# A change to a kernel

A Trainium2 kernel in raw Bass. Each change is traced through the code before it is run; then its result is given, and at the end why.

## The inputs

From the reference program:

~~~python
kernel_name = 'mk_seq_preln_d1_jaxref_r8_d2c7a4'
_drawn_inputs = setup_inputs
def setup_inputs(seed: int=0):
    np.random.seed(seed)
    _w = jnp.asarray
    def _L0_attn_setup():
        import jax, jax.numpy as jnp
        import numpy as np
        key = jax.random.key(seed)
        kx, kt = jax.random.split(key)
        b, n, d = (4, 512, 128)
        x = jax.random.normal(kx, (b, n, d), dtype=jnp.float32)
        t = jax.random.normal(kt, (n, d), dtype=jnp.float32)
        return {'x': x, 't': t}
    _L0_attn_in = _L0_attn_setup()
    def _L0_ffn_setup():
        import jax, jax.numpy as jnp
        import numpy as np
        D = 128
        N_EXP = 8
        TOP_K = 1
        key = jax.random.key(seed)
        ks = jax.random.split(key, 7)
        s = 0.02
        return {'x': jax.random.normal(ks[0], (4, 256, D), jnp.float32), 'gate_w': jax.random.normal(ks[1], (D, N_EXP), jnp.float32) * s, 'gate_b': jnp.zeros((N_EXP,), jnp.float32), 'w1': jax.random.normal(ks[2], (N_EXP, D, 4 * D), jnp.float32) * s, 'b1': jnp.zeros((N_EXP, 4 * D), jnp.float32), 'w2': jax.random.normal(ks[3], (N_EXP, 4 * D, D), jnp.float32) * s, 'b2': jnp.zeros((N_EXP, D), jnp.float32)}
    _L0_ffn_in = _L0_ffn_setup()
    _d = {'L0_attn_x': _L0_attn_in['x'], 'L0_attn_t': _L0_attn_in['t'], 'L0_ffn_gate_w': _L0_ffn_in['gate_w'], 'L0_ffn_gate_b': _L0_ffn_in['gate_b'], 'L0_ffn_w1': _L0_ffn_in['w1'], 'L0_ffn_b1': _L0_ffn_in['b1'], 'L0_ffn_w2': _L0_ffn_in['w2'], 'L0_ffn_b2': _L0_ffn_in['b2']}
    _x0 = _d['L0_attn_x']
    _d['L0_attn_x'] = jax.random.normal(jax.random.fold_in(jax.random.key(seed), 1), (4, 512, 128), dtype=_x0.dtype)
    del _x0
    return _d
def setup_inputs(seed=0):
    import zlib
    import numpy as np
    out = dict(_drawn_inputs(seed))
    spreads = {'L0_ffn_gate_b': (0.0, 0.8), 'L0_ffn_b1': (0.0, 0.8), 'L0_ffn_b2': (0.0, 2.0)}
    factors = {'L0_ffn_gate_w': 8.0, 'L0_ffn_w1': 8.0, 'L0_ffn_w2': 8.0}
    for name, (base, spread) in spreads.items():
        noise = np.random.default_rng([zlib.crc32(name.encode()), seed]).standard_normal(out[name].shape)
        drawn = base * np.exp(spread * noise) if base else spread * noise
        out[name] = jnp.asarray(drawn.astype(out[name].dtype))
    for name, factor in factors.items():
        out[name] = (out[name] * factor).astype(out[name].dtype)
    return out
~~~

## The kernel

This version passes the check below.

~~~python
from contextlib import ExitStack
import concourse.bass as bass
from concourse import mybir
P = 128
ALU = mybir.AluOpType
ACT = mybir.ActivationFunctionType
F32 = mybir.dt.float32
I32 = mybir.dt.int32
U32 = mybir.dt.uint32
AX_X = mybir.AxisListType.X
B, N, D = 4, 512, 128
BLK = 2
S = N // BLK // P
KT = N // 2 // P
G = BLK * B * S
NE = 8
FF = 512
C = FF // P
TILES = G + NE - 1
EPS = 1e-5
ROW = D + 4
RSTD, NMR, WGT, TOK = D, D + 1, D + 2, D + 3
REGION = B * N + P
BLANK = NE * REGION
HG = G // BLK
CH = BLK * S
NOB = 4
WARM = 11
ON_ACT = (2, 3, 4, 4)
ON_ACT2 = 2
M_ID, M_RANK, M_ALT, M_PICK, M_CARRY = 0, P, 2 * P, 2 * P + 2, 2 * P + 2 + NE * B
M_IOTA = M_CARRY + NE * (B + 1)
M_REG = M_IOTA + TILES * NE
M_SEED = M_REG + NE
M_COLS = M_SEED + NE
def build(nc, x, taps, gate_w, gate_b, w1, b1, w2, b2, fwd, inv, misc, tok, out):
    with ExitStack() as ctx:
        def sb(name, shape, dt=F32):
            return ctx.enter_context(nc.sbuf_tensor(name, shape, dt))
        def sem(name):
            return ctx.enter_context(nc.semaphore(name))
        x_sb = sb("x_sb", [P, BLK, B, S, D])
        xn = sb("xn", [P, BLK, S, B, D])
        t_sb = sb("t_sb", [P, BLK, S, D])
        fwd_sb = sb("fwd_sb", [P, S, KT, 2, P])
        inv_sb = sb("inv_sb", [P, KT, 2, S, P])
        misc_sb = sb("misc_sb", [P, M_COLS])
        ones_sb = sb("ones_sb", [P, P])
        tok_sb = sb("tok_sb", [P, G], I32)
        gw_sb = sb("gw_sb", [P, NE])
        gb_sb = sb("gb_sb", [P, NE])
        w1_sb = sb("w1_sb", [P, NE, FF])
        w2_sb = sb("w2_sb", [P, NE, C, D])
        b1_sb = sb("b1_sb", [P, NE, C])
        b2_sb = sb("b2_sb", [P, NE, D])
        st = sb("st", [P, G, 6])
        mv = sb("mv", [P, G, 2])
        var = sb("var", [P, G])
        half = sb("half", [P, G])
        rstd = sb("rstd", [P, G])
        nmr = sb("nmr", [P, G])
        ts = sb("ts", [P, KT, BLK, 2, D])
        k0i = sb("k0i", [P, KT, 2, D])
        t_alt = sb("t_alt", [P, KT, 3, D])
        k1r = sb("k1r", [P, KT, D])
        k1i = sb("k1i", [P, KT, 2, D])
        pr = sb("pr", [P, KT, 3, 2, 2, N])
        ya = sb("ya", [P, KT, BLK, 2, N])
        rows = sb("rows", [P, G, ROW])
        xT = sb("xT", [P, G, P])
        df, ex, sc, pos = (sb(n, [P, CH, NE, B]) for n in ("df", "ex", "sc", "pos"))
        oh = sb("oh", [P, CH + 1, NE, 1 + B])
        cum = sb("cum", [P, CH, NE, 1 + B])
        m8 = sb("m8", [P, CH, 4, B])
        free = sb("free", [P, NE])
        cnt = sb("cnt", [P, NE])
        cnti = sb("cnti", [P, 2, NE], I32)
        ends = sb("ends", [P, 3, NE])
        freei = sb("freei", [P, NE], I32)
        slot = sb("slot", [P, G], U32)
        cmp = sb("cmp", [P, 3, TILES, NE])
        ecnt = sb("ecnt", [P, 2, TILES])
        eidx = sb("eidx", [P, TILES], I32)
        tfirst = sb("tfirst", [P, TILES], I32)
        blank = sb("blank", [P, ROW])
        xs = sb("xs", [P, TILES, ROW])
        xsn = sb("xsn", [P, 4, D])
        xsT = sb("xsT", [P, 4, P])
        wst = sb("wst", [P, 4, C, P])
        hT = sb("hT", [P, 2, C, P])
        yb = sb("yb", [P, 2, D])
        ob = sb("ob", [P, NOB, D])
        ib = sb("ib", [P, NOB, 1], U32)
        warm = sb("warm", [P, 2])
        ps = ctx.enter_context(nc.psum_tensor("ps", [P, 8, 512], F32))
        scratch = nc.dram_tensor("scratch", [BLANK + P, ROW], F32)
        x_in = [[sem(f"x_in{k}{h}") for h in range(2)] for k in range(BLK)]
        t_in, fwd_in, inv_in, misc_in, tok_in = (sem(n) for n in ("t_in", "fwd_in", "inv_in", "misc_in", "tok_in"))
        gate_in, w1_in, w2_in, b1_in, b2_in = (sem(n) for n in ("gate_in", "w1_in", "w2_in", "b1_in", "b2_in"))
        dve_step = sem("dve_step")
        pool_step = sem("pool_step")
        ones_set = sem("ones_set")
        half_set = sem("half_set")
        blank_set, blank_out = sem("blank_set"), sem("blank_out")
        free_row, bn_done, seeded = sem("free_row"), sem("bn_done"), sem("seeded")
        var_done, rstd_done, nmr_done = sem("var_done"), sem("rstd_done"), sem("nmr_done")
        xn_act, xn_dve = sem("xn_act"), sem("xn_dve")
        t_spec, t_copied, k0_done, alt_done, k1_done = (sem(n) for n in ("t_spec", "t_copied", "k0_done", "alt_done", "k1_done"))
        x_spec, prods, y_conv = sem("x_spec"), sem("prods"), sem("y_conv")
        y_spec = [sem(f"y_spec{kt}") for kt in range(KT)]
        sums = sem("sums")
        tok_set = sem("tok_set")
        xt_psum, xt_done, logits = sem("xt_psum"), sem("xt_done"), sem("logits")
        df_done, ex_done, oh_done, cum_done, ranked = (sem(n) for n in ("df_done", "ex_done", "oh_done", "cum_done", "ranked"))
        free_done, blanks_out, tfirst_done = sem("free_done"), sem("blanks_out"), sem("tfirst_done")
        eidx_done, slot_done, rows_out = sem("eidx_done"), sem("slot_done"), sem("rows_out")
        xs_in = [sem(f"xs_in{n}") for n in range(TILES)]
        xsn_done, xsT_psum, xsT_done = sem("xsn_done"), sem("xsT_psum"), sem("xsT_done")
        wst_done, h_psum, h_done = sem("wst_done"), sem("h_psum"), sem("h_done")
        y_psum, yb_done, o_done = sem("y_psum"), sem("yb_done"), sem("o_done")
        o_out = [sem(f"o_out{n}") for n in range(NOB)]
        xng = xn.rearrange("p k s b d -> p (k s b) d")
        ident = misc_sb[:, M_ID:M_ID + P]
        rank_w = misc_sb[:, M_RANK:M_RANK + P]
        alt, nalt = misc_sb[:, M_ALT:M_ALT + 1], misc_sb[:, M_ALT + 1:M_ALT + 2]
        pick = misc_sb[:, M_PICK:M_PICK + NE * B]
        carry = misc_sb[:, M_CARRY:M_IOTA]
        iota = misc_sb[0:1, M_IOTA:M_REG].rearrange("p (t e) -> p t e", e=NE)
        region = misc_sb[:, M_REG:M_SEED]
        seed = misc_sb[:, M_SEED:M_COLS]
        lg_ps = [ps[:, c, 0:NE * B] for c in range(CH)]
        rank_ps = [ps[:, c, NE * B:2 * NE * B] for c in range(CH)]
        free_ps = ps[:, 0, 2 * NE * B:2 * NE * B + NE]
        def x_group(g):
            k, s, b = g // HG, g // B % S, g % B
            return x_sb[:, k, b, s, :]
        def load_groups(n):
            return [n // 2 * HG + s * B + n % 2 * 2 + b for s in range(S) for b in range(2)]
        def x_normalized(eng, n):
            eng.wait_ge(xn_act, sum(ON_ACT[:n]))
            eng.wait_ge(xn_dve, sum(4 - a for a in ON_ACT[:n]))
        def halves(a, k, h):
            return a.rearrange("p (k s h b) -> p k h s b", k=BLK, s=S, h=2)[:, k, h]
        def flat(a):
            return a.rearrange("p e g -> p (e g)")
        def by_group(a):
            return a.rearrange("p e g -> p g e")
        def all_e(a):
            return a.unsqueeze(1).to_broadcast([P, NE, B])
        def blank_tails(eng, experts):
            eng.wait_ge(free_done, 1)
            for e in experts:
                r = eng.value_load(freei[0:1, e:e + 1], min_val=0, max_val=BLANK - P)
                eng.dma_start(scratch[bass.ds(r, P), :], blank[:]).then_inc(blanks_out, 16)
        block = ctx.enter_context(nc.Block())
        @block.sync
        def _(sp):
            xv = x.rearrange("b (k p s) d -> k p b (s d)", k=BLK, s=S)
            def load_x(k, h):
                sp.dma_start(x_sb[:, k, 2 * h:2 * h + 2].rearrange("p b s d -> p b (s d)"),
                             xv[k, :, 2 * h:2 * h + 2, :]).then_inc(x_in[k][h], 16)
            load_x(0, 0)
            sp.dma_start(fwd_sb.rearrange("p a b c d -> p (a b c d)"), fwd).then_inc(fwd_in, 16)
            load_x(0, 1)
            load_x(1, 0)
            load_x(1, 1)
            sp.dma_start(inv_sb.rearrange("p a b c d -> p (a b c d)"), inv).then_inc(inv_in, 16)
            sp.dma_start(tok_sb[:], tok).then_inc(tok_in, 16)
            sp.dma_start(gw_sb[:], gate_w).then_inc(gate_in, 16)
            sp.dma_start(gb_sb[0:1, :], gate_b.partition_broadcast(1)).then_inc(gate_in, 16)
            sp.dma_start(b1_sb[:], b1.rearrange("e (p c) -> p e c", c=C)).then_inc(b1_in, 16)
            sp.dma_start(b2_sb.rearrange("p e d -> p (e d)"),
                          b2.rearrange("e d -> (e d)").partition_broadcast(P)).then_inc(b2_in, 16)
            sp.dma_start(w1_sb[:], w1.rearrange("e d f -> d e f")).then_inc(w1_in, 16)
            sp.dma_start(w2_sb.rearrange("p e c d -> p e (c d)"),
                         w2.rearrange("e (p c) d -> p e (c d)", c=C)).then_inc(w2_in, 16)
            sp.wait_ge(blank_set, 2)
            sp.dma_start(scratch[BLANK:BLANK + P, :], blank[:]).then_inc(blanks_out, 16)
            blank_tails(sp, range(0, NE, 2))
            sp.wait_ge(tfirst_done, 1)
            sp.wait_ge(blanks_out, 16 * (NE + 1))
            sp.wait_ge(rows_out, 16 * G)
            for t in range(TILES):
                r = sp.value_load(tfirst[0:1, t:t + 1], min_val=0, max_val=BLANK)
                sp.dma_start(xs[:, t, :], scratch[bass.ds(r, P), :]).then_inc(xs_in[t], 16)
        @block.scalar
        def _(act):
            act.dma_start(t_sb.rearrange("p k s d -> p k (s d)"),
                          taps.rearrange("(k p s) d -> p k (s d)", k=BLK, s=S)).then_inc(t_in, 16)
            act.dma_start(misc_sb[:], misc).then_inc(misc_in, 16)
            act.wait_ge(half_set, 1)
            nc.scalar.activation(warm[:, 1:2], half[:, 0:1], ACT.Identity)
            def normalize(src, g, scale, bias):
                nc.scalar.activation(xng[:, g, :], src, ACT.Identity, bias=bias, scale=scale).then_inc(xn_act, 1)
            for n in range(2 * BLK):
                act.wait_ge(nmr_done, n + 1)
                for g in load_groups(n)[:ON_ACT[n]]:
                    normalize(x_group(g), g, rstd[:, g:g + 1], nmr[:, g:g + 1])
                if n == 1:
                    for kt in range(KT):
                        act.wait_ge(t_spec, kt + 1)
                        nc.scalar.activation(ts[:, kt].rearrange("p k r d -> p (k r d)"), ps[:, 6 + kt, :],
                                             ACT.Copy).then_inc(t_copied, 1)
                    for kt in range(KT):
                        act.wait_ge(t_copied, kt + 1)
                        nc.scalar.activation(k0i[:, kt, 0, :], ts[:, kt, 0, 1, :], ACT.Copy, scale=-1.0).then_inc(k0_done, 1)
                        nc.scalar.activation(k0i[:, kt, 1, :], ts[:, kt, 0, 1, :], ACT.Copy).then_inc(k0_done, 1)
                    act.wait_ge(misc_in, 16)
                    for kt in range(KT):
                        nc.scalar.activation(t_alt[:, kt, 0:2, :], ts[:, kt, 0], ACT.Copy, scale=alt).then_inc(alt_done, 1)
                        nc.scalar.activation(t_alt[:, kt, 2, :], ts[:, kt, 0, 0, :], ACT.Copy, scale=nalt).then_inc(alt_done, 1)
            def gate_exp(c):
                act.wait_ge(df_done, c + 1)
                nc.scalar.activation(flat(ex[:, c]), flat(df[:, c]), ACT.Exp).then_inc(ex_done, 1)
            act.wait_ge(x_spec, 3 * BLK * KT)
            for c in range(CH):
                act.wait_ge(nmr_done, 2 * BLK + c + 1)
                for g in range(B * c, B * c + ON_ACT2):
                    normalize(rows[:, g, 0:D], g, rows[:, g, RSTD:RSTD + 1], rows[:, g, NMR:NMR + 1])
                if c >= 1:
                    gate_exp(c - 1)
                act.wait_ge(xt_psum, c + 1)
                nc.scalar.activation(xT[:, B * c:B * c + B, :].rearrange("p g d -> p (g d)"),
                                     ps[:, CH + c % 2, :], ACT.Copy).then_inc(xt_done, 1)
            gate_exp(CH - 1)
            act.wait_ge(half_set, 1)
            nc.scalar.activation(warm[:, 0:1], half[:, 0:1], ACT.Gelu)
            act.wait_ge(blank_set, 2)
            blank_tails(act, range(1, NE, 2))
            act.wait_ge(b1_in, 16)
            act.wait_ge(eidx_done, 1)
            def step(t, par):
                e = act.value_load(eidx[0:1, t:t + 1], min_val=0, max_val=NE - 1)
                act.wait_ge(h_psum, t + 1)
                if t >= 2:
                    act.wait_ge(y_psum, t - 1)
                for c in range(C):
                    last = nc.scalar.activation(hT[:, par % 2, c, :], ps[:, 2 + par % 2, c * P:(c + 1) * P], ACT.Gelu,
                                                bias=b1_sb[:, bass.ds(e, 1), c])
                last.then_inc(h_done, 1)
            for t in range(TILES):
                step(t, t % 4)
        @block.gpsimd
        def _(pool):
            nc.gpsimd.memset(ones_sb[:], 1.0).then_inc(ones_set, 1)
            nc.gpsimd.memset(half[:], -0.5).then_inc(half_set, 1)
            nc.gpsimd.memset(blank[:, 0:TOK], 0.0).then_inc(blank_set, 1)
            nc.gpsimd.memset(blank.bitcast(I32)[:, TOK:TOK + 1], B * N).then_inc(blank_set, 1)
            pool.wait_ge(half_set, 1)
            def inv_sqrt(n, r, v, w, mr):
                pool.wait_ge(var_done, n + 1)
                nc.gpsimd.tensor_tensor(r, v, w, ALU.pow).then_inc(rstd_done, 1)
                pool.wait_ge(rstd_done, n + 1)
                nc.gpsimd.tensor_tensor(mr, mr, r, ALU.mult).then_inc(nmr_done, 1)
            for n in range(2 * BLK):
                inv_sqrt(n, *(halves(a, n // 2, n % 2) for a in (rstd, var, half, nmr)))
            for kt in range(KT):
                pool.wait_ge(alt_done, 2 * kt + 2)
                nc.gpsimd.tensor_tensor(k1r[:, kt, :], ts[:, kt, 1, 0, :], t_alt[:, kt, 1, :], ALU.subtract).then_inc(k1_done, 1)
                nc.gpsimd.tensor_tensor(k1i[:, kt, 0, :], t_alt[:, kt, 2, :], ts[:, kt, 1, 1, :], ALU.subtract).then_inc(k1_done, 1)
                nc.gpsimd.tensor_tensor(k1i[:, kt, 1, :], t_alt[:, kt, 0, :], ts[:, kt, 1, 1, :], ALU.add).then_inc(k1_done, 1)
            pool.wait_ge(tok_in, 16)
            nc.gpsimd.tensor_copy(rows.bitcast(I32)[:, :, TOK], tok_sb[:]).then_inc(tok_set, 1)
            for n, (kt, term) in enumerate(((0, 0), (1, 0), (0, 1), (1, 1))):
                pool.wait_ge(prods, n + 1)
                nc.gpsimd.tensor_tensor(ya[:, kt, term], pr[:, kt, term, 0], pr[:, kt, term, 1], ALU.add
                                        ).then_inc(sums if term else y_spec[kt], 1)
            pool.wait_ge(prods, 5)
            nc.gpsimd.tensor_tensor(pr[:, 0, 2, 0], pr[:, 0, 2, 0], pr[:, 0, 2, 1], ALU.add).then_inc(sums, 1)
            RSTD_AFTER = {2: 3}
            def scatter(g):
                nc.gpsimd.indirect_dma_start(
                    out=scratch.ap(), out_offset=bass.IndirectOffsetOnAxis(ap=slot[:, g:g + 1], axis=0),
                    in_=rows[:, g, :], in_offset=None).then_inc(rows_out, 16)
            pool.wait_ge(tok_set, 1)
            def inv_sqrt_x1(c):
                g0, g1 = B * c, B * c + B
                inv_sqrt(2 * BLK + c, rows[:, g0:g1, RSTD], var[:, g0:g1], half[:, g0:g1], rows[:, g0:g1, NMR])
            pool.wait_ge(sums, 3)
            nc.gpsimd.tensor_tensor(ya[:, 0, 1], ya[:, 0, 1], pr[:, 0, 2, 0], ALU.add).then_inc(y_spec[0], 1)
            inv_sqrt_x1(0)
            inv_sqrt_x1(1)
            inv_sqrt_x1(2)
            for g in range(G):
                if g % B == 0:
                    pool.wait_ge(slot_done, g // B + 1)
                if g in RSTD_AFTER:
                    inv_sqrt_x1(RSTD_AFTER[g])
                scatter(g)
            for t in range(TILES):
                pool.wait_ge(o_done, t + 1)
                nc.gpsimd.indirect_dma_start(
                    out=out, out_offset=bass.IndirectOffsetOnAxis(ap=ib[:, t % NOB, :], axis=0),
                    in_=ob[:, t % NOB, :], in_offset=None, bounds_check=B * N - 1, oob_is_err=False
                ).then_inc(o_out[t % NOB], 16)
            for n in range(NOB):
                pool.wait_ge(o_out[n], 16 * len(range(n, TILES, NOB)))
        @block.vector
        def _(dve):
            done = [0]
            def link(ins):
                done[0] += 1
                ins.then_inc(dve_step, 1)
                dve.wait_ge(dve_step, done[0])
            def bn(groups, src):
                for g in groups:
                    last = nc.vector.bn_stats(st[:, g, :], src(g))
                return last
            def aggregate(groups, pick, mr):
                for g in groups:
                    last = nc.vector.bn_aggr(mv[:, g, :], st[:, g, :])
                link(last)
                nc.vector.tensor_scalar(mr, pick(mv[:, :, 0]), -1.0, None, ALU.mult)
                nc.vector.tensor_scalar(pick(var), pick(mv[:, :, 1]), EPS, None, ALU.add).then_inc(var_done, 1)
            def normalize(g, src, r):
                nc.vector.tensor_scalar(xng[:, g, :], src, mv[:, g, 0:1], r, ALU.subtract, ALU.mult).then_inc(xn_dve, 1)
            def stats_x(n):
                dve.wait_ge(x_in[n // 2][n % 2], 16)
                link(bn(load_groups(n), x_group))
                def pick(a):
                    return halves(a, n // 2, n % 2)
                aggregate(load_groups(n), pick, pick(nmr))
            def normalize_x(n):
                dve.wait_ge(rstd_done, n + 1)
                for g in load_groups(n)[ON_ACT[n]:]:
                    normalize(g, x_group(g), rstd[:, g:g + 1])
            stats_x(0)
            normalize_x(0)
            stats_x(1)
            stats_x(2)
            normalize_x(1)
            stats_x(3)
            def times(kt, term, b0=0, b1=B):
                if term == 2:
                    spec = ps[:, 4 + 2 * kt:6 + 2 * kt, :]
                else:
                    spec = ps[:, b0 + kt, :].rearrange("p (r n) -> p r n", r=2)
                spec = spec.rearrange("p r (b d) -> p r b d", d=D)
                re = k1r[:, kt] if term == 1 else ts[:, kt, 0, 0, :]
                im = k1i[:, kt] if term == 1 else k0i[:, kt]
                to = pr[:, kt, term, :, :, b0 * D:b1 * D].rearrange("p n r (b d) -> p n r b d", d=D)
                nc.vector.tensor_tensor(to[:, 0], spec, re.unsqueeze(1).unsqueeze(1).to_broadcast([P, 2, b1 - b0, D]), ALU.mult)
                return nc.vector.tensor_tensor(to[:, 1], spec[:, ::-1], im.unsqueeze(2).to_broadcast([P, 2, b1 - b0, D]),
                                               ALU.mult)
            dve.wait_ge(k0_done, 2 * KT)
            for h in range(2):
                for kt in range(KT):
                    dve.wait_ge(x_spec, 4 * h + 2 * kt + 2)
                    last = times(kt, 0, 2 * h, 2 * h + 2)
                    if h:
                        last.then_inc(prods, 1)
            dve.wait_ge(k1_done, 3 * KT)
            for kt in range(KT):
                times(kt, 1, 0, 2)
                times(kt, 1, 2, 4).then_inc(prods, 1)
            for kt in range(KT):
                dve.wait_ge(x_spec, 10 + 2 * kt)
                times(kt, 2).then_inc(prods, 1)
            def last_spectrum():
                dve.wait_ge(prods, 6)
                link(nc.vector.tensor_tensor(pr[:, 1, 2, 0], pr[:, 1, 2, 0], pr[:, 1, 2, 1], ALU.add))
                dve.wait_ge(sums, 2)
                nc.vector.tensor_tensor(ya[:, 1, 1], ya[:, 1, 1], pr[:, 1, 2, 0], ALU.add).then_inc(y_spec[1], 1)
            def make_x1(c):
                k, s = c // S, c % S
                dve.wait_ge(y_conv, c + 1)
                link(nc.vector.tensor_tensor(rows[:, B * c:B * c + B, 0:D], x_sb[:, k, :, s, :],
                                             ps[:, c, :].rearrange("p (b d) -> p b d", d=D), ALU.add))
                bn(range(B * c, B * c + B), lambda g: rows[:, g, 0:D]).then_inc(bn_done, 1)
            def stats_x1(c):
                g0 = B * c
                dve.wait_ge(bn_done, c + 1)
                aggregate(range(g0, g0 + B), lambda a: a[:, g0:g0 + B], rows[:, g0:g0 + B, NMR])
            def normalize_x1(c):
                dve.wait_ge(rstd_done, 2 * BLK + c + 1)
                for g in range(B * c + ON_ACT2, B * c + B):
                    normalize(g, rows[:, g, 0:D], rows[:, g, RSTD:RSTD + 1])
            def choose(c):
                lg_v = lg_ps[c].rearrange("p (e g) -> p e g", g=B)
                dve.wait_ge(logits, c + 1)
                link(nc.vector.tensor_reduce(m8[:, c, 0], by_group(lg_v), AX_X, ALU.max))
                nc.vector.tensor_tensor(df[:, c], lg_v, all_e(m8[:, c, 0]), ALU.subtract).then_inc(df_done, 1)
                dve.wait_ge(df_done, c + 1)
                link(nc.vector.scalar_tensor_tensor(flat(sc[:, c]), flat(df[:, c]), 0.0, pick, ALU.is_ge, ALU.mult))
                link(nc.vector.tensor_reduce(m8[:, c, 1], by_group(sc[:, c]), AX_X, ALU.max))
                nc.vector.tensor_tensor(oh[:, c, :, 1:], sc[:, c], all_e(m8[:, c, 1]), ALU.is_equal).then_inc(oh_done, 1)
                dve.wait_ge(oh_done, c + 1)
                dve.wait_ge(seeded, c + 1)
                nc.vector.tensor_tensor_scan(flat(cum[:, c]), carry, flat(oh[:, c]), 0.0, ALU.mult, ALU.add).then_inc(cum_done, 1)
                dve.wait_ge(cum_done, c + 1)
                nc.vector.tensor_copy(oh[:, c + 1, :, 0], cum[:, c, :, B]).then_inc(seeded, 1)
            def weigh(c):
                dve.wait_ge(ex_done, c + 1)
                link(nc.vector.tensor_reduce(m8[:, c, 2], by_group(ex[:, c]), AX_X, ALU.add))
                nc.vector.reciprocal(rows[:, B * c:B * c + B, WGT], m8[:, c, 2])
            def place(c):
                dve.wait_ge(ranked, c + 1)
                link(nc.vector.tensor_tensor(pos[:, c], rank_ps[c].rearrange("p (e g) -> p e g", g=B), oh[:, c, :, 1:], ALU.mult))
                link(nc.vector.tensor_reduce(m8[:, c, 3], by_group(pos[:, c]), AX_X, ALU.add))
                nc.vector.tensor_copy(slot[:, B * c:B * c + B], m8[:, c, 3]).then_inc(slot_done, 1)
            nc.vector.tensor_copy(oh[:, 0, :, 0], seed).then_inc(seeded, 1)
            last_spectrum()
            make_x1(0)
            stats_x1(0)
            make_x1(1)
            normalize_x1(0)
            stats_x1(1)
            make_x1(2)
            normalize_x1(1)
            stats_x1(2)
            choose(0)
            normalize_x1(2)
            weigh(0)
            place(0)
            make_x1(3)
            stats_x1(3)
            choose(1)
            normalize_x1(3)
            weigh(1)
            place(1)
            choose(2)
            weigh(2)
            place(2)
            choose(3)
            weigh(3)
            place(3)
            dve.wait_ge(free_row, 1)
            link(nc.vector.tensor_copy(free[0:1, :], free_ps[0:1, :]))
            nc.vector.tensor_copy(freei[0:1, :], free[0:1, :]).then_inc(free_done, 1)
            link(nc.vector.tensor_tensor(cnt[0:1, :], free[0:1, :], region[0:1, :], ALU.subtract))
            link(nc.vector.tensor_scalar(cnti[0:1, 0], cnt[0:1, :], float(P - 1), None, ALU.add))
            link(nc.vector.tensor_scalar(cnti[0:1, 1], cnti[0:1, 0], 7, None, ALU.logical_shift_right))
            link(nc.vector.tensor_tensor_scan(ends[0:1, 0], ones_sb[0:1, 0:NE], cnti[0:1, 1], 0.0, ALU.mult, ALU.add))
            link(nc.vector.tensor_tensor(ends[0:1, 1], ends[0:1, 0], cnti[0:1, 1], ALU.subtract))
            def per_tile(a):
                return a.unsqueeze(1).to_broadcast([1, TILES, NE])
            nc.vector.tensor_tensor(cmp[0:1, 0], per_tile(ends[0:1, 0]), iota, ALU.is_le)
            nc.vector.tensor_tensor(cmp[0:1, 1], per_tile(ends[0:1, 1]), iota, ALU.is_le)
            link(nc.vector.tensor_tensor(cmp[0:1, 2], iota, per_tile(ends[0:1, 1]), ALU.subtract))
            nc.vector.tensor_reduce(ecnt[0:1, 0], cmp[0:1, 0], AX_X, ALU.add)
            nc.vector.tensor_tensor(cmp[0:1, 1], cmp[0:1, 1], cmp[0:1, 0], ALU.subtract)
            link(nc.vector.scalar_tensor_tensor(cmp[0:1, 2], cmp[0:1, 2], float(P), per_tile(region[0:1, :]),
                                                ALU.mult, ALU.add))
            link(nc.vector.scalar_tensor_tensor(cmp[0:1, 2], cmp[0:1, 2], float(-BLANK), cmp[0:1, 1], ALU.add, ALU.mult))
            nc.vector.tensor_scalar(eidx[0:1, :], ecnt[0:1, 0], float(NE - 1), None, ALU.min).then_inc(eidx_done, 1)
            link(nc.vector.tensor_reduce(ecnt[0:1, 1], cmp[0:1, 2], AX_X, ALU.add))
            nc.vector.tensor_scalar(tfirst[0:1, :], ecnt[0:1, 1], float(BLANK), None, ALU.add).then_inc(tfirst_done, 1)
            dve.wait_ge(eidx_done, 1)
            dve.wait_ge(w1_in, 16)
            dve.wait_ge(b2_in, 16)
            expert = {}
            def finish(t, par):
                e = expert.pop(t)
                dve.wait_ge(y_psum, t + 1)
                nc.vector.tensor_tensor(yb[:, par % 2, :].unsqueeze(1), ps[:, 4 + par % 2, 0:D].unsqueeze(1),
                                        b2_sb[:, bass.ds(e, 1), :], ALU.add).then_inc(yb_done, 1)
                if t >= NOB:
                    dve.wait_ge(o_out[par], (t - par) * (16 // NOB))
                nc.vector.tensor_copy(ib[:, par, :], xs.bitcast(U32)[:, t, TOK:TOK + 1])
                dve.wait_ge(yb_done, t + 1)
                nc.vector.scalar_tensor_tensor(ob[:, par, :], yb[:, par % 2, :], xs[:, t, WGT:WGT + 1], xs[:, t, 0:D],
                                               ALU.mult, ALU.add).then_inc(o_done, 1)
            def step(t, par):
                if 0 <= t + 2 < TILES:
                    u = t + 2
                    e = expert[u] = dve.value_load(eidx[0:1, u:u + 1], min_val=0, max_val=NE - 1)
                    if u >= 4:
                        dve.wait_ge(h_psum, u - 3)
                    nc.vector.tensor_copy(wst[:, (par + 2) % 4], w1_sb[:, bass.ds(e, 1), :].rearrange("p e (q c) -> p (e c) q", c=C)
                                          ).then_inc(wst_done, 1)
                if t + 3 < TILES:
                    u = t + 3
                    dve.wait_ge(xs_in[u], 16)
                    if u >= 4:
                        dve.wait_ge(xsT_psum, u - 3)
                    nc.vector.tensor_scalar(xsn[:, u % 4, :], xs[:, u, 0:D], xs[:, u, RSTD:RSTD + 1], xs[:, u, NMR:NMR + 1],
                                            ALU.mult, ALU.add).then_inc(xsn_done, 1)
                if 0 <= t + 2 < TILES:
                    dve.wait_ge(xsT_psum, t + 3)
                    nc.vector.tensor_copy(xsT[:, (par + 2) % 4, :], ps[:, par % 2, 0:P]).then_inc(xsT_done, 1)
                if t >= 1:
                    finish(t - 1, (par - 1) % 4)
            for t in range(-3, TILES + 1):
                step(t, t % 4)
        @block.tensor
        def _(pe):
            def transform(dst, kt, ri, rhs):
                for s in range(S):
                    last = nc.tensor.matmul(dst, fwd_sb[:, s, kt, ri, :], rhs[s], start=(s == 0), stop=(s == S - 1))
                return last
            pe.wait_ge(ones_set, 1)
            for _ in range(WARM):
                nc.tensor.matmul(ps[:, 0, 0:P], ones_sb[:], ones_sb[:], start=True, stop=True)
            pe.wait_ge(fwd_in, 16)
            pe.wait_ge(t_in, 16)
            for kt in range(KT):
                for k in range(BLK):
                    for ri in range(2):
                        q = (2 * k + ri) * D
                        last = transform(ps[:, 6 + kt, q:q + D], kt, ri, [t_sb[:, k, s, :] for s in range(S)])
                last.then_inc(t_spec, 1)
            for k, b0, b1 in ((0, 0, 2), (0, 2, 4), (1, 0, 4)):
                x_normalized(pe, 2 * k + b1 // 2)
                for kt in range(KT):
                    for ri in range(2):
                        if k:
                            to = ps[:, 4 + 2 * kt + ri, :]
                        else:
                            to = ps[:, b0 + kt, ri * 2 * D:(ri + 1) * 2 * D]
                        if k and kt:
                            pe.wait_ge(t_copied, ri + 1)
                        transform(to, kt, ri, [xn[:, k, s, b0:b1, :] for s in range(S)]
                                  ).then_inc(x_spec, 1)
            def inverse(c, n):
                k, s = c // S, c % S
                kt = 1 - n if k else n
                pe.wait_ge(y_spec[kt], k + 1)
                for ri in range(2):
                    last = nc.tensor.matmul(ps[:, c, :], inv_sb[:, kt, ri, s, :], ya[:, kt, k, ri, :],
                                            start=(n == 0 and ri == 0), stop=(n == 1 and ri == 1))
                if n == 1:
                    last.then_inc(y_conv, 1)
            pe.wait_ge(inv_in, 16)
            pe.wait_ge(prods, 4)
            def transposes(c):
                pe.wait_ge(xn_act, sum(ON_ACT) + ON_ACT2 * (c + 1))
                pe.wait_ge(xn_dve, G - sum(ON_ACT) + (B - ON_ACT2) * (c + 1))
                if c >= 2:
                    pe.wait_ge(xt_done, c - 1)
                for b in range(B):
                    last = nc.tensor.transpose(ps[:, CH + c % 2, b * P:(b + 1) * P], xng[:, B * c + b, :], ident)
                last.then_inc(xt_psum, 1)
            def gate_logits(c):
                lg_v = lg_ps[c].rearrange("p (e g) -> p g e", g=B)
                nc.tensor.matmul(lg_v, ones_sb[0:1, :], gb_sb[0:1, :].unsqueeze(1).to_broadcast([1, B, NE]),
                                 start=True, stop=False)
                pe.wait_ge(xt_done, c + 1)
                for b in range(B):
                    last = nc.tensor.matmul(lg_v[:, b, :], xT[:, B * c + b, :], gw_sb[:], start=False, stop=(b == B - 1))
                last.then_inc(logits, 1)
            def keep_warm(n):
                for _ in range(n):
                    nc.tensor.matmul(ps[:, 7, 0:P], ones_sb[:], ones_sb[:], start=True, stop=True)
            def ranks(c):
                rank_v = rank_ps[c].rearrange("p (e g) -> p e g", g=B)
                pe.wait_ge(oh_done, c + 1)
                nc.tensor.matmul(rank_v, rank_w, oh[:, c, :, 1:], start=True, stop=False)
                pe.wait_ge(cum_done, c + 1)
                nc.tensor.matmul(rank_v, ones_sb[:], cum[:, c, :, 1:], start=False, stop=True).then_inc(ranked, 1)
            inverse(0, 0)
            inverse(0, 1)
            inverse(1, 0)
            inverse(1, 1)
            inverse(2, 0)
            inverse(2, 1)
            pe.wait_ge(misc_in, 16)
            pe.wait_ge(gate_in, 32)
            pe.wait_ge(prods, 6)
            transposes(0)
            inverse(3, 0)
            gate_logits(0)
            inverse(3, 1)
            transposes(1)
            ranks(0)
            gate_logits(1)
            transposes(2)
            keep_warm(9)
            ranks(1)
            gate_logits(2)
            transposes(3)
            keep_warm(6)
            ranks(2)
            gate_logits(3)
            keep_warm(6)
            ranks(3)
            nc.tensor.matmul(free_ps, ones_sb[:], cum[:, CH - 1, :, B], start=True, stop=True).then_inc(free_row, 1)
            pe.wait_ge(w2_in, 16)
            pe.wait_ge(eidx_done, 1)
            pe.wait_ge(free_done, 1)
            def step(t, par):
                if t + 2 < TILES:
                    u = t + 2
                    pe.wait_ge(xsn_done, u + 1)
                    if u >= 2:
                        pe.wait_ge(xsT_done, u - 1)
                    nc.tensor.transpose(ps[:, par % 2, 0:P], xsn[:, (par + 2) % 4, :], ident).then_inc(xsT_psum, 1)
                if 0 <= t + 1 < TILES:
                    u = t + 1
                    pe.wait_ge(xsT_done, u + 1)
                    pe.wait_ge(wst_done, u + 1)
                    if u >= 2:
                        pe.wait_ge(h_done, u - 1)
                    for c in range(C):
                        last = nc.tensor.matmul(ps[:, 3 - par % 2, c * P:(c + 1) * P], wst[:, (par + 1) % 4, c, :],
                                                xsT[:, (par + 1) % 4, :], start=True, stop=True)
                    last.then_inc(h_psum, 1)
                if t >= 0:
                    e = pe.value_load(eidx[0:1, t:t + 1], min_val=0, max_val=NE - 1)
                    pe.wait_ge(h_done, t + 1)
                    if t >= 2:
                        pe.wait_ge(yb_done, t - 1)
                    for c in range(C):
                        last = nc.tensor.matmul(ps[:, 4 + par % 2, 0:D], hT[:, par % 2, c, :], w2_sb[:, bass.ds(e, 1), c, :],
                                                start=(c == 0), stop=(c == C - 1))
                    last.then_inc(y_psum, 1)
            for t in range(-2, TILES):
                step(t, t % 4)
_INS = ['L0_attn_x', 'L0_attn_t', 'L0_ffn_gate_w', 'L0_ffn_gate_b', 'L0_ffn_w1', 'L0_ffn_b1', 'L0_ffn_w2', 'L0_ffn_b2']
def _constants(np):
    L = 2 * N // BLK
    k = np.arange(L // 2)
    n = np.arange(N // BLK)
    th = 2 * np.pi * np.outer(n, k + 0.5) / L
    f = np.stack([np.cos(th), -np.sin(th)], 1)
    fwd = f.reshape(P, S, 2, KT, P).transpose(0, 1, 3, 2, 4)
    inv = (f * (2.0 / L)).reshape(P, S, 2, KT, P).transpose(4, 3, 2, 1, 0)
    misc = np.zeros((P, M_COLS))
    misc[:, M_ID:M_ID + P] = np.eye(P)
    misc[:, M_RANK:M_RANK + P] = np.triu(np.ones((P, P)), 1) - 1
    misc[:, M_ALT] = 1 - 2 * (np.arange(P) % 2)
    misc[:, M_ALT + 1] = -misc[:, M_ALT]
    misc[:, M_PICK:M_CARRY] = np.repeat(np.arange(NE, 0, -1), B)
    misc[:, M_CARRY:M_IOTA] = np.tile(np.arange(B + 1) > 0, NE)
    misc[:, M_IOTA:M_REG] = np.repeat(np.arange(TILES), NE)
    misc[:, M_REG:M_SEED] = np.arange(NE) * REGION
    misc[:, M_SEED:] = np.arange(NE) * (REGION // P)
    kk, ss, bb = np.meshgrid(np.arange(BLK), np.arange(S), np.arange(B), indexing="ij")
    tok = (bb * N + kk * (N // BLK) + ss).reshape(1, G) + S * np.arange(P)[:, None]
    return (fwd.reshape(P, -1).astype(np.float32), inv.reshape(P, -1).astype(np.float32),
            misc.astype(np.float32), tok.astype(np.int32))
def kernel(**inputs):
    import numpy as _np
    import concourse.bacc as _bacc
    from concourse import mybir as _mybir
    from concourse.bass_utils import run_bass_kernel_spmd as _run
    nc = _bacc.Bacc("TRN2", target_bir_lowering=False, num_devices=1)
    arrays, args = {}, []
    named = [(n, _np.ascontiguousarray(inputs[n])) for n in _INS]
    named += list(zip(("fwd", "inv", "misc", "tok"), map(_np.ascontiguousarray, _constants(_np))))
    for name, a in named:
        arrays[f"in_{name}_dram"] = a
        args.append(nc.dram_tensor(f"in_{name}_dram", a.shape, _mybir.dt.from_np(a.dtype), kind="ExternalInput").ap())
    out = nc.dram_tensor("out_0_dram", (B * N, D), _mybir.dt.float32, kind="ExternalOutput").ap()
    build(nc, *args, out)
    r = _run(nc, [arrays], core_ids=[0])
    return r.results[0]["out_0_dram"].reshape(B, N, D)
~~~

## The check

Each version is built for the chip and then run in the instruction-level simulator with its race detector on. The run must end, and the outputs must be finite and agree with the reference within bounds. A version can fail by a data race, a semaphore race, a deadlock, NaN or inf, wrong values, a read of memory that it has not written, or a refusal by the build. The simulator fills memory that was never written with NaN and refuses most reads of bytes that still belong to an earlier tile.

## Change 1, to the kernel above

~~~diff
--- before.py
+++ after.py
@@ -152,6 +152,13 @@
             for e in experts:
                 r = eng.value_load(freei[0:1, e:e + 1], min_val=0, max_val=BLANK - P)
                 eng.dma_start(scratch[bass.ds(r, P), :], blank[:]).then_inc(blanks_out, 16)
+        def load_tiles(eng, tiles):
+            eng.wait_ge(tfirst_done, 1)
+            eng.wait_ge(blanks_out, 16 * (NE + 1))
+            eng.wait_ge(rows_out, 16 * G)
+            for t in tiles:
+                r = eng.value_load(tfirst[0:1, t:t + 1], min_val=0, max_val=BLANK)
+                eng.dma_start(xs[:, t, :], scratch[bass.ds(r, P), :]).then_inc(xs_in[t], 16)
         block = ctx.enter_context(nc.Block())
         @block.sync
         def _(sp):
@@ -177,12 +184,7 @@
             sp.wait_ge(blank_set, 2)
             sp.dma_start(scratch[BLANK:BLANK + P, :], blank[:]).then_inc(blanks_out, 16)
             blank_tails(sp, range(0, NE, 2))
-            sp.wait_ge(tfirst_done, 1)
-            sp.wait_ge(blanks_out, 16 * (NE + 1))
-            sp.wait_ge(rows_out, 16 * G)
-            for t in range(TILES):
-                r = sp.value_load(tfirst[0:1, t:t + 1], min_val=0, max_val=BLANK)
-                sp.dma_start(xs[:, t, :], scratch[bass.ds(r, P), :]).then_inc(xs_in[t], 16)
+            load_tiles(sp, [t for t in range(TILES) if t != 1])
         @block.scalar
         def _(act):
             act.dma_start(t_sb.rearrange("p k s d -> p k (s d)"),
@@ -227,6 +229,7 @@
             nc.scalar.activation(warm[:, 0:1], half[:, 0:1], ACT.Gelu)
             act.wait_ge(blank_set, 2)
             blank_tails(act, range(1, NE, 2))
+            load_tiles(act, [1])
             act.wait_ge(b1_in, 16)
             act.wait_ge(eidx_done, 1)
             def step(t, par):
@@ -460,14 +463,17 @@
                 dve.wait_ge(yb_done, t + 1)
                 nc.vector.scalar_tensor_tensor(ob[:, par, :], yb[:, par % 2, :], xs[:, t, WGT:WGT + 1], xs[:, t, 0:D],
                                                ALU.mult, ALU.add).then_inc(o_done, 1)
+            def hold_w1(u):
+                e = expert[u] = dve.value_load(eidx[0:1, u:u + 1], min_val=0, max_val=NE - 1)
+                if u >= 4:
+                    dve.wait_ge(h_psum, u - 3)
+                nc.vector.tensor_copy(wst[:, u % 4], w1_sb[:, bass.ds(e, 1), :].rearrange("p e (q c) -> p (e c) q", c=C)
+                                      ).then_inc(wst_done, 1)
+            for u in range(3):
+                hold_w1(u)
             def step(t, par):
-                if 0 <= t + 2 < TILES:
-                    u = t + 2
-                    e = expert[u] = dve.value_load(eidx[0:1, u:u + 1], min_val=0, max_val=NE - 1)
-                    if u >= 4:
-                        dve.wait_ge(h_psum, u - 3)
-                    nc.vector.tensor_copy(wst[:, (par + 2) % 4], w1_sb[:, bass.ds(e, 1), :].rearrange("p e (q c) -> p (e c) q", c=C)
-                                          ).then_inc(wst_done, 1)
+                if t >= 0 and t + 3 < TILES:
+                    hold_w1(t + 3)
                 if t + 3 < TILES:
                     u = t + 3
                     dve.wait_ge(xs_in[u], 16)
@@ -477,6 +483,8 @@
                                             ALU.mult, ALU.add).then_inc(xsn_done, 1)
                 if 0 <= t + 2 < TILES:
                     dve.wait_ge(xsT_psum, t + 3)
+                    if t + 2 >= 4:
+                        dve.wait_ge(h_psum, t - 1)
                     nc.vector.tensor_copy(xsT[:, (par + 2) % 4, :], ps[:, par % 2, 0:P]).then_inc(xsT_done, 1)
                 if t >= 1:
                     finish(t - 1, (par - 1) % 4)
@@ -577,6 +585,8 @@
             pe.wait_ge(w2_in, 16)
             pe.wait_ge(eidx_done, 1)
             pe.wait_ge(free_done, 1)
+            pe.wait_ge(blanks_out, 16 * (NE + 1))
+            keep_warm(14)
             def step(t, par):
                 if t + 2 < TILES:
                     u = t + 2
~~~

### Trace

1. The hunks, in order.
 - A helper `load_tiles(eng, tiles)` carries the waits on `tfirst_done`, `blanks_out` and `rows_out`, then a `value_load` and a DMA `scratch` -> `xs[:, t, :]` with `xs_in[t]`.
 - SP uses it for every tile except 1.
 - ACT uses it for tile 1, between `blank_tails` and `act.wait_ge(b1_in, 16)`.
 - DVE gets `hold_w1(u)`, writing `wst[:, u % 4]` and incrementing `wst_done`. It is called for u = 0..2 ahead of the loop, then for t + 3 inside `step`.
 - DVE adds `dve.wait_ge(h_psum, t - 1)` before the `xsT` copy.
 - PE adds a wait on `blanks_out` and `keep_warm(14)`, which writes `ps[:, 7, 0:P]`.

2. Constants: S = 2, KT = 2, G = 16, CH = 4, NE = 8, TILES = 23. The totals are `rows_out` 256 and `blanks_out` 16 * 9 = 144.

3. SP tile loads. The list is 0, 2, 3, ..., 22, which is 22 loads. With ACT's tile 1 all 23 columns of `xs` are written once, each with its own `xs_in[t]`. The three waits removed from SP reappear at the head of `load_tiles` in the same order, so nothing is lost.

4. Can ACT's load read `scratch` or `tfirst` too early? The helper waits `tfirst_done >= 1`, set by the DVE `tensor_scalar` that writes `tfirst`. It then waits for 144 on `blanks_out`, the sum of SP's one fixed write, SP's four tails and ACT's four tails. Last it waits for 256 on `rows_out`, which is all 16 scatters. The Trainium skill's DMA page says the full increment is what means data landed, and that one queue gives no order between DMAs. Both counts here are totals over every increment, so no partial mixture can meet them. The read is ordered after all writers.

5. Is the ACT transfer legal? ACT issues HWDGE copies, both sides are fp32, and there is no cast or indirection. The destination is 128 partitions of SBUF. `bass.ds(r, P)` with r at most BLANK stays within BLANK + P rows. `tfirst`, `xs`, `scratch` and `xs_in` exist before the helper is called.

6. Could ACT block for ever there? It has already issued `gate_exp(3)`, the Gelu warm-up and its four tails.
 - `tfirst_done` needs DVE through place(3) and the count chain. place(3) needs `ranked` 4, which PE reaches without any later ACT output.
 - `rows_out` needs Pool's scatters, gated by `slot_done` up to 4 and by `rstd` work, all upstream.
 - SP's share of `blanks_out` needs `free_done` and `blank_set`.
 None of these waits on ACT's tile steps. DVE step -2 waits `xs_in[1]`, which ACT issues before it waits for `h_psum`. There is no cycle.

7. PE's added wait on `blanks_out` to 144: the increments come from SP and ACT after `free_done`, which DVE sets after `free_row`. PE increments `free_row` before this wait. The ACT tails come before `load_tiles(act, [1])`. It closes without PE's help.

8. `keep_warm(14)` and bank 7. Who reads bank 7? The taps spectrum was copied by ACT under `t_copied`, and `times(1, 2)` reads banks 6 and 7 and increments `prods` to 6. PE has `pe.wait_ge(prods, 6)` before `transposes(0)`, so both readers are finished. Afterwards the tile loop uses banks `par % 2` (0, 1), `2..3` and `4 + par % 2` (4, 5). No engine touches bank 7 during the burst. Operands are `ones_sb`, set under `ones_set`, with output in PSUM of 128 columns. Successive writes come from TensorE alone, in program order by the PSUM page, and use one full-array tile, so no row-tile conflict arises.

9. `wst` values and counts. Calls go 0, 1, 2, then step 0 gives 3, step 1 gives 4, and step 19 gives 22. Step 20 has t + 3 = 23 and stops. `wst_done` rises in tile order to 23, and PE's `pe.wait_ge(wst_done, u + 1)` matches tile u. Slots 0..3 are fresh for u < 4. At u = 4 (step 1) the wait is `h_psum >= 1`, so tile 0's matmuls, the readers of slot 0, are done. At u = 12 (step 9) it is 9, meaning tile 8. At u = 22 it is 19, meaning tile 18. Each is exactly the previous owner. The first three copies follow `dve.wait_ge(w1_in, 16)` and `eidx_done`.

10. Did the old `h_psum` wait also protect `xsT`? Formerly the copy for t + 2 was preceded by `h_psum >= t - 1`. In the new order, hold_w1(t + 3) waits for t when t >= 1, but nothing at t = 20. The line `if t + 2 >= 4: dve.wait_ge(h_psum, t - 1)` waits at t = 20 for 19, covering tile 18, the last reader of slot 22 % 4 = 2; `hold_w1(22)` already waited for 19 in step 19, so it only repeats that wait. At t = 2 it waits for 1, covering tile 0. The `xsT` overwrite is ordered.

11. Does the earlier hold deadlock the pipeline? At DVE step t it waits `h_psum >= t`, so h(t - 1), issued in PE step t - 2, must finish.
 - PE first transposes tile t: it needs `xsn_done` t + 1, from DVE step t - 3, and `xsT_done` t - 1, from step t - 4.
 - h(t - 1) needs `xsT_done` t, from DVE step t - 3, `wst_done` t, and `h_done` t - 2.
 - ACT tile t - 3 needs `h_psum` t - 2 and `y_psum` t - 4, both earlier on PE.
 - PE's y(t - 3) needs `h_done` t - 2 and `yb_done` t - 4, i.e. finish(t - 5), executed in DVE step t - 4.
 All DVE contributions are from steps before t. Numerically at t = 5: h(4) needs transpose 5, `xsT` 4 from DVE step 2, `wst` 4 from step 1, and gelu 2. It proceeds. The new `xsT` wait asks for one less and is weaker.

12. `expert` entries: hold_w1 sets u before finish(u) pops it, with up to five live values (t - 1 .. t + 3) instead of four. Is there a register shortage? The growth is one register on DVE. The Trainium skill does not give a register count, and nothing printed suggests four was the edge.

13. `xsn` slots: the `xsT_psum >= u - 3` wait stands unchanged. PSUM banks 0 and 1 still alternate under `xsT_done >= u - 1` on PE. The value of `(par + 2) % 4` equals (t + 2) % 4, as before, and `u % 4` in hold_w1 agrees with PE's `(par + 1) % 4` for u = t + 1, negative t included. For t = -1, par is 3 and the slot is 0.

14. Weighing. No unordered pair, short count, cycle or changed arithmetic was found. The riskiest new access is the `xsT` overwrite after `wst` was moved a tile ahead, notably at t = 20, closed by the wait for `h_psum` 19 in `hold_w1(22)`, which `dve.wait_ge(h_psum, t - 1)` repeats. Next is ACT's read of `scratch`, closed by `eng.wait_ge(rows_out, 16 * G)`. The small residue is register pressure on DVE. The forecast is a pass.

Verdict before the run: it passes the check (chance of passing: 94 in 100).

### Result

The version passed the check.

## Why change 1 passed

A near version failed with a semaphore race:

~~~text
SemaphoreRace: PE (I-2956) waits for semaphore $153 rows_out >= 176, which can be met by Pool (I-1537) (incremented it to 16), Pool (I-1540) (incremented it to 32), Pool (I-1547) (incremented it to 48), Pool (I-1550) (incremented it to 64), Pool (I-1554) (incremented it to 80), Pool (I-1557) (incremented it to 96), Pool (I-1560) (incremented it to 112), Pool (I-1563) (incremented it to 128), Pool (I-1567) (incremented it to 144), Pool (I-1570) (incremented it to 160), Pool (I-1573) (incremented it to 176) and also by Pool (I-1557) (incremented it to 96), Pool (I-1560) (incremented it to 112), Pool (I-1563) (incremented it to 128), Pool (I-1567) (incremented it to 144), Pool (I-1570) (increme [cut]
~~~

From that version to this one:

~~~diff
--- before.py
+++ after.py
@@ -586,6 +586,6 @@
             pe.wait_ge(eidx_done, 1)
             pe.wait_ge(free_done, 1)
-            pe.wait_ge(rows_out, 16 * (G - 5))
-            keep_warm(22)
+            pe.wait_ge(blanks_out, 16 * (NE + 1))
+            keep_warm(14)
             def step(t, par):
                 if t + 2 < TILES:
~~~

The easiest place to break is the new PE wait ahead of `keep_warm`. The passing version has `pe.wait_ge(blanks_out, 16 * (NE + 1))`, which is 144. Nine DMAs increment `blanks_out`: the fixed write, four tails from SP and four from ACT, each by 16. So 144 is the whole total and only one set of increments can meet it.

The near version had `pe.wait_ge(rows_out, 16 * (G - 5))`, which is 176, while the 16 scatters raise `rows_out` to 256. The message says the wait "can be met by" the increments up to I-1573 "and also by" another list that starts at I-1557 and is cut off. Eleven completions out of sixteen meet 176, and which eleven is not fixed. The DMA page supports this: completion is not in issue order, and only the full increments show that the data landed. The checker's rule, in line with the message, is that an increment the wait did not count must be ordered after the wait or after the increments that it counted; here nothing orders the scatters' completions in either way.

The `load_tiles` helper keeps to the same rule: it waits for 144 on `blanks_out` and for `16 * G`, 256, on `rows_out`, again complete totals, so ACT's read of `scratch` is ordered. The count of warm-up matmuls, 22 or 14, is not what the message names.

The trace in hindsight. The forecast was right. Step 4 decided it: it recounted both totals, 144 and 256, and noted that "no partial mixture can meet them". Step 7 took the PE wait to the same 144 and tested it for deadlock, leaving the semaphore-race side to step 4. One detail of step 7 is false: it puts all the increments of `blanks_out` after `free_done`, but SP's fixed write waits only for `blank_set`, and only the eight tails follow `free_done`. Its conclusion stands, since that write does not need PE either. Step 12 rested on a guess, that "nothing printed suggests four was the edge" for registers; the pass settles that this build fits. The pass also agrees with steps 10 and 11 on slot reuse and on the absence of a cycle in the simulator; timing on a chip is not run.

To carry over. When a wait is added on a semaphore raised by several DMAs in flight, count all their increments and check that the threshold is the complete total, or that every increment left out is ordered after the wait or after the increments counted, because otherwise a partial count can be met by different completions.
